# A change to a kernel

A Trainium2 kernel in raw Bass. Each change is traced through the code before it is run; then its result is given, and at the end why.

## The reference

~~~python
import numpy as np
import jax
import jax.numpy as jnp
def _softmax(x, axis=-1):
    return jax.nn.softmax(x, axis=axis)
def _gelu(x):
    return jax.nn.gelu(x, approximate=True)
def _silu(x):
    return jax.nn.silu(x)
def _sigmoid(x):
    return jax.nn.sigmoid(x)
def _layernorm(x, axis=-1, eps=1e-05):
    m = jnp.mean(x, axis=axis, keepdims=True)
    v = jnp.var(x, axis=axis, keepdims=True)
    return (x - m) / jnp.sqrt(v + eps)
def _scatter_add(tgt, idx, src, axis=0):
    return tgt.at[idx].add(src)
def _segment_sum(src, seg, n):
    return jax.ops.segment_sum(src, seg, n)
kernel_name = 'mk_xattn_ffn_d1_seqx_r8_110481'
def setup_inputs(seed: int=0):
    np.random.seed(seed)
    _w = jnp.asarray
    def _rec_inputs():
        import jax
        import jax.numpy as jnp
        _rk = jax.random.key(seed)
        x = -0.0005207 + 1.001 * jax.random.normal(jax.random.fold_in(_rk, 1), (2, 512, 128), jnp.float32)
        _lenS = 512 - jax.random.randint(jax.random.fold_in(_rk, 7), (2,), 0, max(1, 512 // 4) + 1, jnp.int32)
        _lenS2 = 77 - jax.random.randint(jax.random.fold_in(_rk, 8), (2,), 0, max(1, 77 // 4) + 1, jnp.int32)
        _ctx_1024P = jax.random.normal(jax.random.fold_in(_rk, 11), (2, 16, 128), jnp.float32)
        _ctx_1024c = jax.random.dirichlet(jax.random.fold_in(_rk, 511), 0.3 * jnp.ones((16,), jnp.float32), (2, 77))
        _ctx_1024t = jnp.einsum('bsk,bkd->bsd', _ctx_1024c, _ctx_1024P)
        _ctx_1024t = _ctx_1024t * jax.lax.rsqrt(jnp.mean(jnp.square(_ctx_1024t)) + 1e-12) * 0.953939
        ctx_1024 = 4.13588e-05 + 0.999923 * (_ctx_1024t + 0.3 * jax.random.normal(jax.random.fold_in(_rk, 611), (2, 77, 128), jnp.float32))
        return (x, ctx_1024)
    x, ctx_1024 = _rec_inputs()
    def _L0_xattn_setup():
        import jax, jax.numpy as jnp
        import numpy as np
        DIM = 128
        DIM_CTX = 128
        DIM_HEAD = 64
        HEADS = 16
        INNER = DIM_HEAD * HEADS
        EPS = 1e-05
        def _split_heads(t):
            b, n, _ = t.shape
            return t.reshape(b, n, HEADS, DIM_HEAD).transpose(0, 2, 1, 3)
        key = jax.random.key(seed)
        ks = jax.random.split(key, 6)
        b, n, m = (2, 128, 512)
        x = jax.random.normal(ks[0], (b, n, DIM), dtype=jnp.float32)
        context = jax.random.normal(ks[1], (b, m, DIM_CTX), dtype=jnp.float32)
        W_q = jax.random.normal(ks[2], (DIM, INNER), dtype=jnp.float32) * DIM ** (-0.5)
        W_kv = jax.random.normal(ks[3], (DIM_CTX, 2 * INNER), dtype=jnp.float32) * DIM_CTX ** (-0.5)
        W_out = jax.random.normal(ks[4], (INNER, DIM), dtype=jnp.float32) * INNER ** (-0.5)
        ln_gamma = jnp.ones((DIM,), dtype=jnp.float32)
        ln_beta = jnp.zeros((DIM,), dtype=jnp.float32)
        return {'x': x, 'context': context, 'W_q': W_q, 'W_kv': W_kv, 'W_out': W_out, 'ln_gamma': ln_gamma, 'ln_beta': ln_beta}
    _L0_xattn_all = _L0_xattn_setup()
    _L0_xattn_in = {k: v for k, v in _L0_xattn_all.items() if k in ('W_q', 'W_kv', 'W_out', 'ln_gamma', 'ln_beta')}
    del _L0_xattn_all
    def _L0_ffn_setup():
        import jax, jax.numpy as jnp
        import numpy as np
        D_MODEL = 128
        D_FF = 512
        NUM_EXPERTS = 8
        TOP_K = 2
        key = jax.random.key(seed)
        ks = jax.random.split(key, 9)
        s = 0.02
        x = jax.random.normal(ks[0], (2, 256, D_MODEL), dtype=jnp.float32)
        Wg = jax.random.normal(ks[1], (D_MODEL, NUM_EXPERTS), dtype=jnp.float32) * s
        bg = jnp.zeros((NUM_EXPERTS,), dtype=jnp.float32)
        W1 = jax.random.normal(ks[2], (NUM_EXPERTS, D_MODEL, D_FF), dtype=jnp.float32) * s
        b1 = jnp.zeros((NUM_EXPERTS, D_FF), dtype=jnp.float32)
        W3 = jax.random.normal(ks[3], (NUM_EXPERTS, D_MODEL, D_FF), dtype=jnp.float32) * s
        b3 = jnp.zeros((NUM_EXPERTS, D_FF), dtype=jnp.float32)
        W2 = jax.random.normal(ks[4], (NUM_EXPERTS, D_FF, D_MODEL), dtype=jnp.float32) * s
        b2 = jnp.zeros((NUM_EXPERTS, D_MODEL), dtype=jnp.float32)
        return {'x': x, 'Wg': Wg, 'bg': bg, 'W1': W1, 'b1': b1, 'W3': W3, 'b3': b3, 'W2': W2, 'b2': b2}
    _L0_ffn_all = _L0_ffn_setup()
    _L0_ffn_in = {k: v for k, v in _L0_ffn_all.items() if k in ('Wg', 'bg', 'W1', 'b1', 'W3', 'b3', 'W2', 'b2')}
    del _L0_ffn_all
    return {'x': x, 'ctx_1024': ctx_1024, 'L0_xattn_W_q': _L0_xattn_in['W_q'], 'L0_xattn_W_kv': _L0_xattn_in['W_kv'], 'L0_xattn_W_out': _L0_xattn_in['W_out'], 'L0_xattn_ln_gamma': _L0_xattn_in['ln_gamma'], 'L0_xattn_ln_beta': _L0_xattn_in['ln_beta'], 'L0_ffn_Wg': _L0_ffn_in['Wg'], 'L0_ffn_bg': _L0_ffn_in['bg'], 'L0_ffn_W1': _L0_ffn_in['W1'], 'L0_ffn_b1': _L0_ffn_in['b1'], 'L0_ffn_W3': _L0_ffn_in['W3'], 'L0_ffn_b3': _L0_ffn_in['b3'], 'L0_ffn_W2': _L0_ffn_in['W2'], 'L0_ffn_b2': _L0_ffn_in['b2']}
def reference(x, ctx_1024, L0_xattn_W_q, L0_xattn_W_kv, L0_xattn_W_out, L0_xattn_ln_gamma, L0_xattn_ln_beta, L0_ffn_Wg, L0_ffn_bg, L0_ffn_W1, L0_ffn_b1, L0_ffn_W3, L0_ffn_b3, L0_ffn_W2, L0_ffn_b2):
    import jax
    import jax.numpy as jnp
    def _L0_xattn_ref(x, context, W_q, W_kv, W_out, ln_gamma, ln_beta):
        import jax, jax.numpy as jnp
        import numpy as np
        DIM = 128
        DIM_CTX = 128
        DIM_HEAD = 64
        HEADS = 16
        INNER = DIM_HEAD * HEADS
        EPS = 1e-05
        def _split_heads(t):
            b, n, _ = t.shape
            return t.reshape(b, n, HEADS, DIM_HEAD).transpose(0, 2, 1, 3)
        scale = DIM_HEAD ** (-0.5)
        mu = jnp.mean(x, axis=-1, keepdims=True)
        var = jnp.mean(jnp.square(x - mu), axis=-1, keepdims=True)
        xn = (x - mu) * jax.lax.rsqrt(var + EPS) * ln_gamma + ln_beta
        q = _split_heads(xn @ W_q) * scale
        kv = context @ W_kv
        k, v = jnp.split(kv, 2, axis=-1)
        k = _split_heads(k)
        v = _split_heads(v)
        sim = jnp.einsum('bhid,bhjd->bhij', q, k)
        attn = jax.nn.softmax(sim, axis=-1)
        out = jnp.einsum('bhij,bhjd->bhid', attn, v)
        b_, h_, n_, d_ = out.shape
        out = out.transpose(0, 2, 1, 3).reshape(b_, n_, h_ * d_)
        return out @ W_out
    def _L0_ffn_ref(x, Wg, bg, W1, b1, W3, b3, W2, b2):
        import jax, jax.numpy as jnp
        import numpy as np
        D_MODEL = 128
        D_FF = 512
        NUM_EXPERTS = 8
        TOP_K = 2
        logits = x @ Wg + bg
        probs = jax.nn.softmax(logits, axis=-1)
        top_v, top_i = jax.lax.top_k(probs, TOP_K)
        top_v = top_v / (top_v.sum(axis=-1, keepdims=True) + 1e-06)
        onehot = jax.nn.one_hot(top_i, NUM_EXPERTS, dtype=x.dtype)
        combine = jnp.einsum('bsk,bske->bse', top_v, onehot)
        out = jnp.zeros_like(x)
        for e in range(NUM_EXPERTS):
            h = jax.nn.silu(x @ W1[e] + b1[e]) * (x @ W3[e] + b3[e])
            out = out + combine[..., e:e + 1] * (h @ W2[e] + b2[e])
        return out
    x = x + _L0_xattn_ref(_layernorm(x, axis=-1), ctx_1024, L0_xattn_W_q, L0_xattn_W_kv, L0_xattn_W_out, L0_xattn_ln_gamma, L0_xattn_ln_beta)
    x = x + _L0_ffn_ref(_layernorm(x, axis=-1), L0_ffn_Wg, L0_ffn_bg, L0_ffn_W1, L0_ffn_b1, L0_ffn_W3, L0_ffn_b3, L0_ffn_W2, L0_ffn_b2)
    return x
_drawn_inputs = setup_inputs
def setup_inputs(seed=0):
    import zlib
    import numpy as np
    out = dict(_drawn_inputs(seed))
    spreads = {'L0_xattn_ln_gamma': (1.0, 0.2),
     'L0_xattn_ln_beta': (0.0, 0.285),
     'L0_ffn_bg': (0.0, 0.1),
     'L0_ffn_b1': (0.0, 0.8),
     'L0_ffn_b3': (0.0, 0.8),
     'L0_ffn_b2': (0.0, 0.517)}
    factors = {'L0_ffn_W1': 7.125, 'L0_ffn_W3': 7.068, 'L0_ffn_W2': 6.473}
    for name, (base, spread) in spreads.items():
        noise = np.random.default_rng([zlib.crc32(name.encode()), seed]).standard_normal(out[name].shape)
        drawn = base * np.exp(spread * noise) if base else spread * noise
        out[name] = jnp.asarray(drawn.astype(out[name].dtype))
    for name, factor in factors.items():
        out[name] = (out[name] * factor).astype(out[name].dtype)
    return out
~~~

## The kernel

This version passes the check below. Parts that the changes do not touch are left out, as marked.

~~~python
from contextlib import ExitStack
import concourse.bass as bass
from concourse import mybir
F32 = mybir.dt.float32
F32R = mybir.dt.float32r
F16 = mybir.dt.float16
I32 = mybir.dt.int32
U32 = mybir.dt.uint32
ALU = mybir.AluOpType
ACT = mybir.ActivationFunctionType
AX = mybir.AxisListType
P = 128
BANK = 512
# ... lines 14 to 16 left out
def build(nc, x, ctx_in, w_q, w_kv, w_out, gamma, beta, w_g, b_g, w_1, b_1, w_3, b_3, w_2, b_2, out):
    B, S, D = x.shape
# ... lines 19 to 23 left out
    E = w_1.shape[0]
    FF = w_1.shape[2]
    FC = FF // P
    T = B * S // P
    TB = S // P
    HM = H * M
    CH = -(-HM // P)
    N = B * S
    SCALE = DH ** -0.5
    assert D == P and TB * P == BANK and E == 8
    ctx = ExitStack()
    with ctx:
        def sb(name, shape, dt=F32):
            return ctx.enter_context(nc.sbuf_tensor(name, shape, dt))
        def sem(name):
            return ctx.enter_context(nc.semaphore(name))
        psum = ctx.enter_context(nc.psum_tensor("psum", [P, 8, BANK], F32))
        NT = (2 * N - E) // P + E
# ... lines 42 to 47 stand in the diff
        x_sb = sb("x_sb", [P, T, P])
        ctx_sb = sb("ctx_sb", [M, B, P])
        wg_sb = sb("wg_sb", [P, E])
        bg_sb = sb("bg_sb", [P, E])
        early = sb("early", [P, 4 * INNER + PAIRS * P + 4 * PAIRS * B * M])
# ... lines 53 to 60 left out
        kT = early_part(PAIRS * B * M).rearrange("p (a m) -> p a m", a=PAIRS)
        vT = early_part(PAIRS * B * M).rearrange("p (a m) -> p a m", a=PAIRS)
        voT = early_part(B * HM).rearrange("p (b n) -> p b n", b=B)
        b13 = early[:, 0:2 * E * FF].rearrange("p (a e f) -> p a e f", a=2, e=E)
        b2 = early[:, 2 * E * FF:2 * E * FF + E * P].rearrange("p (e d) -> p e d", e=E)
# ... lines 66 to 70 left out
        ctxT = sb("ctxT", [P, B * M])
        g_room = sb("g_room", [P, 2 * B * HM])
        g_hi = g_room[:, 0:B * HM].rearrange("p (b n) -> p b n", b=B).bitcast(F32R)
        g_lo = g_room[:, B * HM:2 * B * HM].rearrange("p (b n) -> p b n", b=B).bitcast(F32R)
        vo = sb("vo", [P, B, CH, P])
# ... lines 76 to 78 left out
        xn = sb("xn", [P, T, P])
# ... lines 80 to 86 left out
        rowsum = sb("rowsum", [P, T, H])
        x2 = sb("x2", [P, T, P])
        xf = sb("xf", [P, T, P])
# ... lines 90 to 103 stand in the diff
        top_i = sb("top_i", [P, T, E], U32)
        mask = sb("mask", [P, T, K, E])
        sel = sb("sel", [P, T, E], F16)
        ranked = sb("ranked", [P, T, K, E])
        rank_i = sb("rank_i", [P, T, K], I32)
        floor_i = sb("floor_i", [P, T, K], I32)
        q_of = sb("q_of", [P, T, K])
        val = sb("val", [P, T, K])
        perm = sb("perm", [P, T, K, P], F16)
        padded = sb("padded", [P, E])
        low_pad = sb("low_pad", [P, E, E])
        base = sb("base", [P, E])
        based = sb("based", [P, T, K, E])
# ... lines 117 to 123 stand in the diff
        eid_f = sb("eid_f", [1, NT])
        eid = sb("eid", [1, NT], I32)
        shifted = sb("shifted", [P, T, E])
# ... lines 127 to 140 stand in the diff
        probT_room = probT[:, :, :, :].rearrange("p n c d -> p (n c d)")
# ... lines 142 to 148 stand in the diff
        ident_z = sem("ident_z")
        const_ok = sem("const_ok")
        pre_mm = sem("pre_mm")
# ... lines 152 to 168 left out
        G = len(groups)
# ... lines 170 to 179 left out
        idx_ok = sem("idx_ok")
        eid_ok = sem("eid_ok")
        row_ok = sem("row_ok")
        r_dve = sem("r_dve")
# ... lines 184 to 191 stand in the diff
        pre_ok = sem("pre_ok")
        silu_ok = sem("silu_ok")
        h_ok = sem("h_ok")
        ht_mm = sem("ht_mm")
        ht_ok = sem("ht_ok")
        y_mm = sem("y_mm")
# ... lines 198 to 206 stand in the diff
        h_groups = [(par, g) for g in kv_groups for par in range(2)]
        def head_cols(a, par, g):
            return a[:, :, (par * PAIRS + g.start) * M:(par * PAIRS + g.stop) * M]
        def bank_heads(bank, g):
            return bank[:, 0:len(g) * B * M].rearrange("p (b n) -> p b n", b=B)
# ... lines 212 to 214 left out
        xn_tiles = [range(0, 1), range(1, TB), range(TB, T)]
# ... lines 216 to 219 left out
        place = {key: n for n, key in enumerate(plan)}
# ... lines 221 to 223 left out
        halves = [range(0, TB), range(TB, T)]
        norms = [halves[0], halves[0], halves[1], halves[1], *groups]
        normed_by = [sum(len(g) for g in norms[:n + 1]) for n in range(len(norms))]
        vo_groups = [(b, range(i, min(i + 4, CH))) for b in range(B) for i in range(0, CH, 4)]
# ... lines 228 to 234 left out
        slot = {key: n for n, key in enumerate(stage)}
        OWN = {("voT", 4): 3, ("voT", 5): 4}
        bank_of, before, rotation = {}, {}, [7, 6]
# ... lines 238 to 241 left out
            before[key] = next((k for k in stage[:slot[key]][::-1] if bank_of[k] == bank_of[key]), None)
        XFT_BANK = [0, 2, 0, 2]
        LG_BANK = [1, 3, 1, 3]
# ... lines 245 to 251 stand in the diff
        def rows(c):
            return min(P, HM - c * P)
        block = ctx.enter_context(nc.Block())
        @block.sync
        def _(sp):
            x_v = x.rearrange("b (t p) d -> p (b t) d", p=P)
            sp.dma_start(x_sb[:, 0:TB, :], x_v[:, 0:TB, :]).then_inc(ld["x0"], 16)
            sp.dma_start(wkv_sb[:, 0:INNER], w_kv[:, 0:INNER]).then_inc(ld["wk"], 16)
            row = 0
            for src in (gamma.rearrange("(o p) -> o p", o=1), beta.rearrange("(o p) -> o p", o=1)):
                sp.dma_start(vec_rows[row:row + src.shape[0], :], src).then_inc(ld["vecs"], 16)
                row += src.shape[0]
            sp.dma_start(wkv_sb[:, INNER:2 * INNER], w_kv[:, INNER:2 * INNER]).then_inc(ld["wv"], 16)
            sp.dma_start(wout_sb, w_out.rearrange("(c p) d -> p c d", p=P)).then_inc(ld["wout"], 16)
            sp.dma_start(wg_sb[:, :], w_g[:, :]).then_inc(ld["router"], 16)
            sp.dma_start(bg_sb[:, :], b_g.partition_broadcast(P)).then_inc(ld["router"], 16)
            for e in range(E):
                sp.dma_start(w13[:, e, 0, :], w_1[e:e + 1, :, :].rearrange("a k n -> (a k) n")).then_inc(ld["experts"], 16)
                sp.dma_start(w13[:, e, 1, :], w_3[e:e + 1, :, :].rearrange("a k n -> (a k) n")).then_inc(ld["experts"], 16)
# ... lines 271 to 276 stand in the diff
                             src.rearrange("e f -> (e f)").partition_broadcast(P)).then_inc(ld["bias"], 16)
            sp.dma_start(early[:, 2 * E * FF:2 * E * FF + E * P],
                         b_2.rearrange("e d -> (e d)").partition_broadcast(P)).then_inc(ld["bias"], 16)
            for n, g in enumerate(groups):
# ... lines 281 to 300 stand in the diff
            pool.wait_ge(ident_z, 1)
            pool.affine_select(out=ident[:, :], in_=ident[:, :], compare_op=ALU.not_equal, fill=1.0,
                               base=0, pattern=[[-1, P]], channel_multiplier=1).then_inc(ident_ok, 1)
            pool.memset(neg_half[:, :], HALF_ROOT).then_inc(const_ok, 1)
            pool.memset(lower[:, :, :], 1.0).then_inc(const_ok, 1)
            pool.memset(before_me[:, :], 1.0).then_inc(const_ok, 1)
            pool.memset(count_init[:, :], 0.0).then_inc(const_ok, 1)
            pool.memset(zero_rows[:, :], 0.0).then_inc(zero_ok, 1)
            def other_constants():
                pool.wait_ge(const_ok, 4)
                pool.affine_select(out=lower[:, :, :], in_=lower[:, :, :], compare_op=ALU.is_gt, fill=0.0,
                                   base=0, pattern=[[1, E], [-1, E]], channel_multiplier=0).then_inc(const_ok, 1)
                pool.affine_select(out=before_me[:, :], in_=before_me[:, :], compare_op=ALU.is_gt, fill=0.0,
                                   base=0, pattern=[[1, P]], channel_multiplier=-1).then_inc(const_ok, 1)
                pool.memset(count_init[0:1, T * E:(T + 1) * E], 63.5).then_inc(const_ok, 1)
                pool.memset(ones[:, :], 1.0).then_inc(const_ok, 1)
# ... lines 317 to 324 stand in the diff
                pool.iota(row_base[:, :], pattern=[[0, 1]], base=PAD_ROW, channel_multiplier=1,
                          allow_small_or_imprecise_dtypes=True).then_inc(const_ok, 1)
                pool.iota(row_of[:, :, :], pattern=[[P, T], [N + P, K]], base=-PAD_ROW, channel_multiplier=1,
                          allow_small_or_imprecise_dtypes=True).then_inc(const_ok, 1)
            def rstd_step(n):
                tiles = slice(norms[n].start, norms[n].stop)
                pool.wait_ge(ln_mv, normed_by[n])
                pool.tensor_scalar(rstd[:, tiles], mv[:, tiles, 1], EPS, None, ALU.add).then_inc(ln_pool, 1)
                pool.wait_ge(ln_pool, 2 * n + 1)
                pool.tensor_tensor(rstd[:, tiles], rstd[:, tiles], neg_half[:, tiles], ALU.pow).then_inc(ln_pool, 1)
# ... lines 335 to 338 left out
            def add_x(t):
                pool.wait_ge(st_free, slot[("y", t)] + 1)
                pool.tensor_tensor(x2[:, t, :], x_sb[:, t, :], xf[:, t, :], ALU.add).then_inc(x2_ok, 1)
            for t in range(T):
                if t >= LAG_T:
                    add_x(t - LAG_T)
                if t - LAG_T == TB - 1:
                    rstd_step(4)
                pool.wait_ge(s_rcp, t + 1)
                pool.tensor_tensor(prob[:, t % NP_, :].rearrange("p (h m) -> p h m", h=H),
                                   prob[:, t % NP_, :].rearrange("p (h m) -> p h m", h=H),
                                   rowsum[:, t, :].rearrange("p (h o) -> p h o", o=1).broadcast_to([P, H, M]),
                                   ALU.mult).then_inc(s_norm, 1)
                if t == 0:
                    second = slice(TB, T)
                    pool.wait_ge(st_free, slot[("xnT", 2)] + 1)
                    pool.tensor_scalar(xn_hi[:, second, :], xnT[:, second, :], 1.0, 1.0, ALU.mult, ALU.mult).then_inc(xn_split, 1)
                    pool.wait_ge(xn_split, 1)
                    pool.tensor_tensor(xn_lo[:, second, :], xnT[:, second, :], xn_hi[:, second, :].bitcast(F32),
                                       ALU.subtract).then_inc(xn_ok[2], 1)
            add_x(T - LAG_T)
            for n in range(5, 4 + G):
                rstd_step(n)
# ... lines 362 to 378 stand in the diff
            for j in range(NT):
                if j + AHEAD < NT:
                    gather(j + AHEAD)
                scatter(j)
        @block.scalar
        def _(act):
            act.dma_start(ctx_sb[:, :, :], ctx_in.rearrange("b m d -> m b d")).then_inc(ld["ctx"], 16)
            act.dma_start(x_sb[:, TB:T, :], x.rearrange("b (t p) d -> p (b t) d", p=P)[:, TB:T, :]).then_inc(ld["x1"], 16)
            act.dma_start(wq_sb, w_q[:, :]).then_inc(ld["wq"], 16)
            def empty_xnT(n, bank):
                tiles = slice(xn_tiles[n].start, xn_tiles[n].stop)
                for dst in (xn_hi, xnT) if n < 2 else (xnT,):
                    ins = act.activation(dst[:, tiles, :], bank[:, 0:len(xn_tiles[n]) * P].rearrange("p (a d) -> p a d", d=P),
                                         ACT.Identity, scale=gamma_sb, bias=beta_sb)
                return ins
            for n, (kind, i) in enumerate(plan):
                bank = psum[:, n % PB, :]
                act.wait_ge(pre_mm, n + 1)
                if kind == "ctxT":
                    ins = act.activation(ctxT[:, :], bank[:, 0:B * M], ACT.Copy)
                elif kind == "vecs":
                    ins = act.activation(vecs[:, :], bank[:, 0:VECS], ACT.Copy)
                elif kind == "wqT":
                    ins = act.activation(wqT[:, 4 * i:4 * i + 4, :], bank.rearrange("p (a d) -> p a d", d=P), ACT.Copy)
                elif kind == "kT":
                    g = kv_groups[i]
                    ins = act.activation(kT[:, g.start:g.stop, :],
                                         bank[:, 0:len(g) * B * M].rearrange("p (a m) -> p a m", a=len(g)), ACT.Copy)
                elif kind == "xnT":
# ... lines 408 to 417 left out
            def empty_xfT(n):
                g = groups[n]
                act.wait_ge(xft_mm, n + 1)
                act.activation(xfT[:, 0:len(g) * P], psum[:, XFT_BANK[n], 0:len(g) * P], ACT.Copy).then_inc(xft_ok, 1)
# ... lines 422 to 448 left out
            for t in range(T):
                for i, g in enumerate(pt_groups):
# ... lines 451 to 460 left out
            for n in range(1, G):
                empty_xfT(n)
            act.wait_ge(shift_ok, 1)
            act.activation(expo[:, :, :], shifted[:, :, :], ACT.Exp).then_inc(expo_ok, 1)
            act.preload_act_table(ACT.Silu)
            def expert_xT(j):
                act.wait_ge(xt_mm, j + 1)
                if j >= 2:
                    act.wait_ge(up_mm, j - 1)
                act.activation(xt[:, j % 2, :], psum[:, 6, 0:P], ACT.Copy).then_inc(xt_ok, 1)
            expert_xT(0)
            for j in range(NT + 1):
                if j + 1 < NT:
                    expert_xT(j + 1)
                if j < NT:
                    act.wait_ge(pre_ok, j + 1)
                    if j >= 2:
                        act.wait_ge(h_ok, j - 1)
                    act.activation(silu[:, j % 2, :], pre[:, j % 3, 0, :], ACT.Silu).then_inc(silu_ok, 1)
                if j >= 1:
                    act.wait_ge(ht_mm, j)
                    if j >= 3:
# ... lines 483 to 488 stand in the diff
                bank = psum[:, n % PB, :]
                dve.wait_ge(pre_mm, n + 1)
                par, g = h_groups[i]
                dve.wait_ge(pre_act, empties(n, "a"))
                dve.scalar_tensor_tensor(
                    out=head_cols(g_lo, par, g), in0=bank_heads(bank, g), scalar=SCALE,
                    in1=head_cols(g_hi, par, g).bitcast(F32), op0=ALU.mult, op1=ALU.subtract).then_inc(pre_dve, 1)
            stat = [0]
            def ln_stats(src, tiles):
                for t in tiles:
                    dve.bn_stats(stats[:, t, :], src[:, t, :]).then_inc(ln_stat, 1)
                    stat[0] += 1
                for k, t in enumerate(tiles):
                    dve.wait_ge(ln_stat, stat[0] - len(tiles) + k + 1)
                    dve.bn_aggr(mv[:, t, :], stats[:, t, :]).then_inc(ln_mv, 1)
            def ln_apply(n, src, dst):
                dve.wait_ge(ln_pool, 2 * n + 2)
                for t in norms[n]:
                    dve.tensor_scalar(dst[:, t, :], src[:, t, :], mv[:, t, 0:1], rstd[:, t:t + 1],
                                      ALU.subtract, ALU.mult).then_inc(ln_out, 1)
            dve.wait_ge(ld["x0"], 16)
            ln_stats(x_sb, halves[0])
            ln_apply(0, x_sb, xn)
            dve.wait_ge(ln_out, TB)
            ln_stats(xn, halves[0])
            dve.wait_ge(ld["x1"], 16)
            ln_stats(x_sb, halves[1])
            ln_apply(1, xn, xn)
            ln_apply(2, x_sb, xn)
            for n, (kind, i) in enumerate(plan):
                if kind == "g":
                    copy_bank(n, kind, i)
                elif kind == "xnT":
                    if i == 1:
                        dve.wait_ge(ln_out, 3 * TB)
                        ln_stats(xn, halves[1])
                    tiles = slice(xn_tiles[i].start, xn_tiles[i].stop)
                    dve.wait_ge(pre_act, empties(n, "a"))
                    dve.tensor_tensor(xn_lo[:, tiles, :], xnT[:, tiles, :], xn_hi[:, tiles, :].bitcast(F32),
                                      ALU.subtract).then_inc(xn_ok[i], 1)
            def scores(t):
                return psum[:, 3 * (t % 2):3 * (t % 2) + 3, :].rearrange("p a n -> p (a n)")[:, 0:HM].rearrange("p (h m) -> p h m", h=H)
# ... lines 531 to 533 left out
            def sums(t):
                dve.wait_ge(s_exp, t + 1)
                dve.tensor_reduce(rowsum[:, t, :], heads(t), AX.X, ALU.add).then_inc(s_dve, 1)
                chain[0] += 1
                dve.wait_ge(s_dve, chain[0])
                dve.reciprocal(rowsum[:, t, :], rowsum[:, t, :]).then_inc(s_rcp, 1)
            for t in range(T):
                dve.wait_ge(s_mm, t + 1)
                dve.tensor_reduce(negmax[:, t, :], scores(t), AX.X, ALU.max, negate=True).then_inc(s_dve, 1)
# ... lines 543 to 546 left out
                dve.tensor_tensor(heads(t), scores(t),
                                  negmax[:, t, :].rearrange("p (h o) -> p h o", o=1).broadcast_to([P, H, M]),
                                  ALU.add).then_inc(s_sub, 1)
                if t == 0:
                    ln_apply(3, xn, xn)
                for k in {T - 3: [0], T - 2: [1], T - 1: [2, 3]}.get(t, []):
                    dve.wait_ge(x2_ok, k + 1)
                    ln_stats(x2, [k])
                if t >= 1:
# ... lines 556 to 562 stand in the diff
                ins.then_inc(r_dve, 1)
                route[0] += 1
                dve.wait_ge(r_dve, route[0])
            def late_stats(t):
                dve.wait_ge(x2_ok, t + 1)
                ln_stats(x2, [t])
            def add_direct(t):
                dve.wait_ge(*((y6_mm, 1) if t == T - 2 else (st_mm, slot[("y", t)] + 1)))
                dve.tensor_tensor(x2[:, t, :], x_sb[:, t, :], y_bank(t), ALU.add).then_inc(x2_ok, 1)
                late_stats(t)
            def top_two(n):
                g = groups[n]
                dve.wait_ge(lg_mm, n + 1)
                link(dve.tensor_tensor(lg[:, g.start:g.stop, :],
                                       psum[:, LG_BANK[n], 0:len(g) * E].rearrange("p (t e) -> p t e", e=E),
                                       bg_sb[:, :].rearrange("p (o e) -> p o e", o=1).broadcast_to([P, len(g), E]), ALU.add))
                for t in g:
                    ins = dve.max(top_v[:, t, :], lg[:, t, :])
                link(ins)
                for t in g:
                    ins = dve.max_index(top_i[:, t, :], top_v[:, t, :], lg[:, t, :])
                link(ins)
                for t in g:
                    ins = dve.tensor_tensor(mask[:, t, :, :],
                                            iota_e[:, :].rearrange("p (o e) -> p o e", o=1).broadcast_to([P, K, E]),
                                            top_i[:, t, 0:K].rearrange("p (k o) -> p k o", o=1).broadcast_to([P, K, E]),
                                            ALU.is_equal)
                link(ins)
                dve.tensor_tensor(sel[:, g.start:g.stop, :], mask[:, g.start:g.stop, 0, :], mask[:, g.start:g.stop, 1, :],
                                  ALU.add).then_inc(sel_ok, 1)
            def ranks(n):
                g = groups[n]
                dve.wait_ge(rk_mm, n + 1)
                for t in g:
                    ins = dve.tensor_tensor(ranked[:, t, :, :], mask[:, t, :, :],
                                            psum[:, RANK_BANK, t * E:(t + 1) * E].rearrange("p (o e) -> p o e", o=1)
                                            .broadcast_to([P, K, E]), ALU.mult)
                ins.then_inc(rk_read, 1)
                dve.wait_ge(rk_read, n + 1)
                with nc.allow_low_precision(reason="counts are whole numbers below 2048"):
                    link(dve.tensor_reduce(rank_i[:, g.start:g.stop, :], ranked[:, g.start:g.stop, :, :], AX.X, ALU.add))
                link(dve.tensor_scalar(floor_i[:, g.start:g.stop, :], rank_i[:, g.start:g.stop, :], -P, None, ALU.bitwise_and))
            def one_hots(n):
                g = groups[n]
                link(dve.tensor_tensor(q_of[:, g.start:g.stop, :], rank_i[:, g.start:g.stop, :], floor_i[:, g.start:g.stop, :],
                                       ALU.subtract))
                link(dve.tensor_tensor(val[:, g.start:g.stop, :], row_of[:, g.start:g.stop, :], q_of[:, g.start:g.stop, :],
                                       ALU.subtract))
                for t in g:
# ... lines 612 to 617 stand in the diff
            add_direct(6)
            ln_apply(5, x2, xf)
            ranks(0)
            ln_apply(6, x2, xf)
# ... lines 622 to 625 left out
            ln_apply(7, x2, xf)
# ... lines 627 to 631 left out
            totals = psum[:, RANK_BANK, T * E:(T + 1) * E]
            link(dve.tensor_scalar(padded[:, :], totals, ROUND_128, ROUND_128, ALU.add, ALU.subtract))
            link(dve.tensor_tensor(low_pad[:, :, :], lower[:, :, :],
                                   padded[:, :].rearrange("p (o e) -> p o e", o=1).broadcast_to([P, E, E]), ALU.mult))
            link(dve.tensor_reduce(base[:, :], low_pad[:, :, :], AX.X, ALU.add))
            link(dve.tensor_tensor(based[:, :, :, :].rearrange("p t k e -> p (t k) e"),
                                   mask[:, :, :, :].rearrange("p t k e -> p (t k) e"),
                                   base[:, :].rearrange("p (o e) -> p o e", o=1).broadcast_to([P, T * K, E]), ALU.mult))
            link(dve.tensor_reduce(start_of[:, :, :], based[:, :, :, :], AX.X, ALU.add))
            link(dve.tensor_tensor(start_of[:, :, :], start_of[:, :, :], floor_i[:, :, :], ALU.add))
            dve.tensor_tensor(tile_hit[:, :, :, :].rearrange("p t k j -> p (t k) j"),
                              iota_j[:, :].rearrange("p (o j) -> p o j", o=1).broadcast_to([P, T * K, NT]),
                              start_of[:, :, :].rearrange("p t (k o) -> p (t k) o", o=1).broadcast_to([P, T * K, NT]),
                              ALU.is_equal).then_inc(hit_ok, 1)
            dve.tensor_tensor(shifted[:, :, :], top_v[:, :, :], top_v[:, :, 0:1].broadcast_to([P, T, E]),
# ... lines 647 to 652 stand in the diff
            link(dve.tensor_reduce(eid_f[:, :], ended[:, :, :], AX.X, ALU.add))
# ... lines 654 to 663 stand in the diff
            def bias_up(j):
                expert[j] = dve.value_load(eid[0:1, j:j + 1], min_val=0, max_val=E - 1)
                dve.wait_ge(up_mm, j + 1)
                if j >= 3:
                    dve.wait_ge(h_ok, j - 2)
                    dve.wait_ge(silu_ok, j - 2)
                dve.tensor_tensor(pre[:, j % 3, :, :], psum[:, 2 * (j % 2):2 * (j % 2) + 2, :],
                                  b13[:, :, bass.ds(expert[j], 1), :].rearrange("p a e f -> p a (e f)"),
                                  ALU.add).then_inc(pre_ok, 1)
# ... lines 673 to 689 stand in the diff
                if j >= 2:
                    bias_down(j - 2)
                if j < NT:
                    dve.wait_ge(silu_ok, j + 1)
# ... lines 694 to 710 stand in the diff
                pe.matmul(dst, w_h, m_h, start=True, stop=False)
                pe.matmul(dst, w_l, m_h, start=False, stop=False)
                return pe.matmul(dst, w_h, m_l, start=False, stop=True)
            def open_pre(n):
# ... lines 715 to 718 left out
                return psum[:, n % PB, :]
            def both_parities(banks, g, done, left, right):
                for k, pair in enumerate(g):
                    for par in range(2):
                        r = slice(DH * par, DH * par + DH)
                        ins = pe.matmul(bank_heads(banks[par], g)[:, :, k * M:(k + 1) * M], left[r, pair, :],
                                        right[r, pair, :].rearrange("p (b m) -> p b m", b=B),
# ... lines 726 to 728 left out
            def tokens_T(n, bank):
                pe.wait_ge(ln_out, 2 * TB * (n // 2 + 1))
                for k, t in enumerate(xn_tiles[n]):
                    ins = pe.transpose(bank[:, k * P:(k + 1) * P], xn[:, t, :], ident[:, :])
                return ins
            pe.wait_ge(ident_ok, 1)
            def warm_up(n):
                for k in range(n):
                    pe.transpose(psum[:, PB - 1, 0:P], ident[:, :], ident[:, :])
            warm_up(10)
            for n, (kind, i) in enumerate(plan):
                if kind == "g":
# ... lines 741 to 746 left out
                if kind == "ctxT":
# ... lines 748 to 817 left out
            def value_chunks(i):
# ... lines 819 to 821 left out
                for k, c in enumerate(g):
                    ins = pe.transpose(bank[0:rows(c), k * P:(k + 1) * P], voT[:, b, c * P:c * P + rows(c)], ident[:, :])
                ins.then_inc(st_mm, 1)
            def tokens_xfT(n):
# ... lines 826 to 828 left out
                elif n >= 2:
                    pe.wait_ge(xft_ok, n - 1)
                pe.wait_ge(ln_out, 2 * T + g.stop)
                for k, t in enumerate(g):
                    ins = pe.transpose(psum[:, XFT_BANK[n], k * P:(k + 1) * P], xf[:, t, :], ident[:, :])
                ins.then_inc(xft_mm, 1)
            def logits(n):
# ... lines 836 to 839 left out
                for k, t in enumerate(g):
                    ins = pe.matmul(psum[:, LG_BANK[n], k * E:(k + 1) * E], xfT[:, k * P:(k + 1) * P], wg_sb[:, :],
                                    start=True, stop=True)
                ins.then_inc(lg_mm, 1)
            def count_ranks(n):
# ... lines 845 to 851 stand in the diff
                    pe.wait_ge(rk_read, n)
                for t in g:
                    pe.matmul(psum[:, RANK_BANK, (t + 1) * E:(T + 1) * E].rearrange("p (s e) -> p s e", e=E), ones[:, :],
                              sel[:, t:t + 1, :].broadcast_to([P, T - t, E]), start=False, stop=False, skip_group_check=True)
                    ins = pe.matmul(psum[:, RANK_BANK, t * E:(t + 1) * E], before_me[:, :], sel[:, t, :],
                                    start=False, stop=True, skip_group_check=True)
                ins.then_inc(rk_mm, 1)
            def slot_rows():
                pe.wait_ge(hit_ok, 1)
                for t in range(T):
                    if t >= T - 2:
                        pe.wait_ge(perm_ok, (t + 1) * K)
                    for k in range(K):
                        ins = pe.matmul(psum[:, IDX_BANK, 0:NT], perm[:, t, k, :], tile_hit[:, t, k, :],
                                        start=(t == 0 and k == 0), stop=(t == T - 1 and k == K - 1))
# ... lines 867 to 876 stand in the diff
                if j >= 2:
                    pe.wait_ge(pre_ok, j - 1)
                for a in range(2):
                    ins = pe.matmul(psum[:, 2 * (j % 2) + a, :], xt[:, j % 2, :],
                                    w13[:, bass.ds(expert[j], 1), a, :].rearrange("p e f -> p (e f)"), start=True, stop=True)
                ins.then_inc(up_mm, 1)
            def gate_T(j):
                pe.wait_ge(h_ok, j + 1)
                if j >= 2:
                    pe.wait_ge(ht_ok, j - 1)
                for c in range(FC):
                    ins = pe.transpose(psum[:, 4 + j % 2, c * P:(c + 1) * P], h[:, j % 2, c * P:(c + 1) * P], ident[:, :])
                ins.then_inc(ht_mm, 1)
            def down(j):
                pe.wait_ge(ht_ok, j + 1)
                if j >= 1:
                    pe.wait_ge(y_ok, j)
                for c in range(FC):
                    ins = pe.matmul(psum[:, 7, 0:P], hT[:, j % 2, c, :],
                                    w2[:, bass.ds(expert[j], 1), c, :].rearrange("p e d -> p (e d)"),
# ... lines 897 to 904 left out
            for t in range(T):
                pe.wait_ge(s_norm, t + 1)
                for i, g in enumerate(pt_groups):
# ... lines 908 to 911 left out
                    for k, c in enumerate(g):
                        ins = pe.transpose(bank[0:rows(c), k * P:(k + 1) * P], prob[:, t % NP_, c * P:c * P + rows(c)], ident[:, :])
# ... lines 914 to 972 left out
~~~

## The check

Each version is built for the chip and then run in the instruction-level simulator with its race detector on. The run must end, and the outputs must be finite and agree with the reference within bounds. A version can fail by a data race, a semaphore race, a deadlock, NaN or inf, wrong values, a read of memory that it has not written, or a refusal by the build. The simulator fills memory that was never written with NaN and refuses most reads of bytes that still belong to an earlier tile.

## Change 1, to the kernel above

~~~diff
--- before.py
+++ after.py
@@ -42,6 +42,7 @@
         K = 2
         PAD_ROW = N
         ROWS = 2 * N + P
+        XW = P + 1
         groups = [range(0, TB), range(TB, TB + 2), range(TB + 2, T - 1), range(T - 1, T)]
         ident = sb("ident", [P, P])
         neg_half = sb("neg_half", [P, T])
@@ -90,14 +91,13 @@
         xfT = sb("xfT", [P, TB * P])
         iota_e = sb("iota_e", [P, E])
         iota_j = sb("iota_j", [P, NT])
-        iota_pad = sb("iota_pad", [P, NT])
         iota_q = sb("iota_q", [P, P])
         row_of = sb("row_of", [P, T, K])
         row_base = sb("row_base", [P, 1])
         before_me = sb("before_me", [P, P], F16)
         ones = sb("ones", [P, P], F16)
         count_init = sb("count_init", [P, (T + 1) * E], F16)
-        zero_rows = sb("zero_rows", [P, P])
+        zero_rows = sb("zero_rows", [P, XW])
         lower = sb("lower", [P, E, E])
         lg = sb("lg", [P, T, E])
         top_v = sb("top_v", [P, T, E])
@@ -117,7 +117,7 @@
         start_of = sb("start_of", [P, T, K])
         tile_hit = sb("tile_hit", [P, T, K, NT], F16)
         idx = sb("idx", [P, NT], U32)
-        unused = sb("unused", [P, NT])
+        second = sb("second", [P, NT])
         out_row = sb("out_row", [P, NT], U32)
         ended = sb("ended", [1, NT, E])
         end_e = sb("end_e", [1, E])
@@ -127,14 +127,12 @@
         expo = sb("expo", [P, T, E])
         zsum = sb("zsum", [P, T])
         den = sb("den", [P, T])
-        gate_w = sb("gate_w", [P, T, K])
+        gate_w = sb("gate_w", [P, K, T])
         w13 = sb("w13", [P, E, 2, FF])
         w2 = sb("w2", [P, E, FC, P])
-        y_back = sb("y_back", [P, K, T, P])
-        xf_dram = nc.dram_tensor("xf_scratch", [ROWS, P], F32, kind="Internal")
-        y_dram = nc.dram_tensor("y_scratch", [ROWS + NT * P, P], F32, kind="Internal")
-        GR = 16
-        YR = 6
+        xf_dram = nc.dram_tensor("xf_scratch", [ROWS, XW], F32, kind="Internal")
+        acc_dram = nc.dram_tensor("acc_scratch", [N + P, P], F32, kind="Internal")
+        YR = 4
         prob_room = prob[:, :, :].rearrange("p n c -> p (n c)")
         pre = prob_room[:, 0:3 * 2 * FF].rearrange("p (n a f) -> p n a f", n=3, a=2)
         silu = prob_room[:, 3 * 2 * FF:4 * 2 * FF].rearrange("p (n f) -> p n f", n=2)
@@ -142,7 +140,7 @@
         h = probT_room[:, 0:2 * FF].rearrange("p (n f) -> p n f", n=2)
         hT = probT_room[:, 2 * FF:4 * FF].rearrange("p (n c d) -> p n c d", n=2, c=FC)
         xt = probT_room[:, 4 * FF:4 * FF + 2 * P].rearrange("p (n d) -> p n d", n=2)
-        xg = g_room[:, 0:GR * P].rearrange("p (n d) -> p n d", n=GR)
+        xg = g_room[:, 0:NT * XW].rearrange("p (n d) -> p n d", n=NT)
         y_sb = xnT[:, 0:YR, :]
         ld = {n: sem("ld_" + n) for n in ("x0", "x1", "ctx", "wq", "wk", "wv", "wout", "router", "vecs", "experts", "bias")}
         ident_ok = sem("ident_ok")
@@ -184,8 +182,10 @@
         zero_ok = sem("zero_ok")
         ones_ok = sem("ones_ok")
         xf_st = sem("xf_st")
-        xg_ok = [sem(f"xg_ok{n}") for n in range(GR)]
-        y_st = [sem(f"y_st{n}") for n in range(YR)]
+        xg_ok = [sem(f"xg_ok{n}") for n in range(NT)]
+        acc_st = sem("acc_st")
+        acc_init = sem("acc_init")
+        gate_ok = sem("gate_ok")
         xt_mm = sem("xt_mm")
         xt_ok = sem("xt_ok")
         up_mm = sem("up_mm")
@@ -198,9 +198,6 @@
         y_ok = sem("y_ok")
         shift_ok = sem("shift_ok")
         expo_ok = sem("expo_ok")
-        back = [sem(f"back{n}") for n in range(B)]
-        half_sum = sem("half_sum")
-        o_ok = sem("o_ok")
         stored = sem("stored")
         PER = BANK // (B * M)
         kv_groups = [range(i, min(i + PER, PAIRS)) for i in range(0, PAIRS, PER)]
@@ -245,7 +242,6 @@
         RANK_BANK, IDX_BANK = 4, 5
         def y_bank(t):
             return psum[:, IDX_BANK, 0:P] if t == T - 2 else stage_bank(("y", t))[:, 0:P]
-        OUT_PARTS = [slice(0, 2), slice(2, 4), slice(4, 6), slice(6, 8)]
         assert T == 8
         def stage_bank(key):
             return psum[:, bank_of[key], :]
@@ -271,6 +267,7 @@
                 sp.dma_start(w2[:, e, :, :], w_2[e:e + 1, :, :].rearrange("a (c k) n -> k (a c) n", k=P)).then_inc(ld["experts"], 16)
             sp.wait_ge(zero_ok, 1)
             sp.dma_start(xf_dram[PAD_ROW:PAD_ROW + P, :], zero_rows[:, :]).then_inc(xf_st, 16)
+            sp.dma_start(acc_dram[N:N + P, :], zero_rows[:, 0:P]).then_inc(acc_init, 16)
             sp.wait_ge(st_free, slot[("vo", len(vo_groups) - 1)] + 1)
             for a, src in enumerate((b_1, b_3)):
                 sp.dma_start(early[:, a * E * FF:(a + 1) * E * FF],
@@ -281,20 +278,20 @@
                 sp.wait_ge(ln_out, 2 * T + g.stop)
                 for k in range(K):
                     row = k * (N + P) + g.start * P
-                    sp.dma_start(xf_dram[row:row + len(g) * P, :].rearrange("(t p) d -> p t d", p=P),
+                    sp.dma_start(xf_dram[row:row + len(g) * P, 0:P].rearrange("(t p) d -> p t d", p=P),
                                  xf[:, g.start:g.stop, :]).then_inc(xf_st, 16)
-            for s in range(YR):
-                sp.wait_ge(y_st[s], 16 * len(range(s, NT, YR)))
-            for b in range(B):
+                sp.dma_start(acc_dram[g.start * P:g.stop * P, :].rearrange("(t p) d -> p t d", p=P),
+                             x2[:, g.start:g.stop, :]).then_inc(acc_init, 16)
+            sp.wait_ge(gate_ok, 1)
+            with nc.allow_non_contiguous_dma(reason="one gate for each row"):
                 for k in range(K):
-                    row = k * (N + P) + b * BANK
-                    sp.dma_start(y_back[:, k, b * TB:(b + 1) * TB, :],
-                                 y_dram[row:row + BANK, :].rearrange("(t p) d -> p t d", p=P)).then_inc(back[b], 16)
-            out_v = out.rearrange("b (t p) d -> p (b t) d", p=P)
-            for n, tiles in enumerate(OUT_PARTS):
-                sp.wait_ge(o_ok, tiles.stop)
-                sp.dma_start(out_v[:, tiles, :], xn[:, tiles, :]).then_inc(stored, 16)
-            sp.wait_ge(stored, 16 * len(OUT_PARTS))
+                    row = k * (N + P)
+                    sp.dma_start(xf_dram[row:row + N, P:P + 1].rearrange("(t p) d -> p t d", p=P),
+                                 gate_w[:, k, :].rearrange("p (t o) -> p t o", o=1)).then_inc(xf_st, 16)
+            sp.wait_ge(acc_st, 16 * NT)
+            out_v = out.rearrange("b n d -> (b n) d")
+            sp.dma_start(out_v[0:BANK, :], acc_dram[0:BANK, :]).then_inc(stored, 16)
+            sp.wait_ge(stored, 32)
         @block.gpsimd
         def _(pool):
             pool.memset(ident[:, :], 0.0).then_inc(ident_z, 1)
@@ -317,8 +314,6 @@
                 pool.iota(iota_e[:, :], pattern=[[1, E]], base=0, channel_multiplier=0,
                           allow_small_or_imprecise_dtypes=True).then_inc(const_ok, 1)
                 pool.iota(iota_j[:, :], pattern=[[P, NT]], base=0, channel_multiplier=0,
-                          allow_small_or_imprecise_dtypes=True).then_inc(const_ok, 1)
-                pool.iota(iota_pad[:, :], pattern=[[P, NT]], base=ROWS - PAD_ROW, channel_multiplier=0,
                           allow_small_or_imprecise_dtypes=True).then_inc(const_ok, 1)
                 pool.iota(iota_q[:, :], pattern=[[1, P]], base=0, channel_multiplier=0,
                           allow_small_or_imprecise_dtypes=True).then_inc(const_ok, 1)
@@ -362,17 +357,18 @@
             def gather(j):
                 if j == 0:
                     pool.wait_ge(idx_ok, 1)
-                    pool.wait_ge(xf_st, 16 * (1 + K * G))
-                elif j >= GR:
-                    pool.wait_ge(xt_mm, j - GR + 1)
-                pool.indirect_dma_start(xg[:, j % GR, :], None, xf_dram[:, :],
-                                        bass.IndirectOffsetOnAxis(ap=idx[:, j:j + 1], axis=0)).then_inc(xg_ok[j % GR], 16)
+                    pool.wait_ge(xf_st, 16 * (1 + K * G + K))
+                pool.indirect_dma_start(xg[:, j, :], None, xf_dram[:, :],
+                                        bass.IndirectOffsetOnAxis(ap=idx[:, j:j + 1], axis=0)).then_inc(xg_ok[j], 16)
             def scatter(j):
                 pool.wait_ge(y_ok, j + 1)
                 if j == 0:
                     pool.wait_ge(row_ok, 1)
-                pool.indirect_dma_start(y_dram[:, :], bass.IndirectOffsetOnAxis(ap=out_row[:, j:j + 1], axis=0),
-                                        y_sb[:, j % YR, :], None).then_inc(y_st[j % YR], 16)
+                    pool.wait_ge(acc_init, 16 * (1 + G))
+                else:
+                    pool.wait_ge(acc_st, 16 * j)
+                pool.indirect_dma_start(acc_dram[:, :], bass.IndirectOffsetOnAxis(ap=out_row[:, j:j + 1], axis=0),
+                                        y_sb[:, j % YR, :], None, compute_op=ALU.add).then_inc(acc_st, 16)
             AHEAD = 8
             for j in range(AHEAD):
                 gather(j)
@@ -483,6 +479,8 @@
                         act.wait_ge(y_mm, j - 2)
                     act.activation(hT[:, (j - 1) % 2, :, :], psum[:, 4 + (j - 1) % 2, :].rearrange("p (c d) -> p c d", c=FC),
                                    ACT.Copy).then_inc(ht_ok, 1)
+            act.wait_ge(acc_st, 16 * NT)
+            act.dma_start(out.rearrange("b n d -> (b n) d")[BANK:N, :], acc_dram[BANK:N, :]).then_inc(stored, 16)
         @block.vector
         def _(dve):
             def copy_bank(n, kind, i):
@@ -556,7 +554,7 @@
                     sums(t - 1)
             ln_apply(4, x2, xf)
             sums(T - 1)
-            dve.wait_ge(const_ok, 14)
+            dve.wait_ge(const_ok, 13)
             dve.wait_ge(ld["router"], 32)
             route = [0]
             def link(ins):
@@ -612,6 +610,14 @@
                     for k in range(K):
                         dve.tensor_scalar(perm[:, t, k, :], iota_q[:, :], q_of[:, t, k:k + 1], val[:, t, k:k + 1],
                                           ALU.is_equal, ALU.mult).then_inc(perm_ok, 1)
+            def gates():
+                dve.wait_ge(expo_ok, 1)
+                link(dve.tensor_reduce(zsum[:, :], expo[:, :, :], AX.X, ALU.add))
+                link(dve.tensor_tensor(den[:, :], expo[:, :, 0], expo[:, :, 1], ALU.add))
+                link(dve.scalar_tensor_tensor(out=den[:, :], in0=zsum[:, :], scalar=1e-6, in1=den[:, :], op0=ALU.mult, op1=ALU.add))
+                link(dve.reciprocal(den[:, :], den[:, :]))
+                dve.tensor_tensor(gate_w[:, :, :], expo[:, :, 0:K].rearrange("p t k -> p k t"),
+                                  den[:, :].rearrange("p (o t) -> p o t", o=1).broadcast_to([P, K, T]), ALU.mult).then_inc(gate_ok, 1)
             late_stats(4)
             top_two(0)
             late_stats(5)
@@ -647,6 +653,7 @@
                               ALU.subtract).then_inc(shift_ok, 1)
             one_hots(2)
             one_hots(3)
+            gates()
             link(dve.tensor_tensor(end_e[:, :], base[0:1, :], padded[0:1, :], ALU.add))
             link(dve.tensor_tensor(ended[:, :, :], iota_j[0:1, :].rearrange("p (j o) -> p j o", o=1).broadcast_to([1, NT, E]),
                                    end_e[:, :].rearrange("p (o e) -> p o e", o=1).broadcast_to([1, NT, E]), ALU.is_ge))
@@ -654,10 +661,9 @@
             dve.tensor_scalar(eid[:, :], eid_f[:, :], float(E - 1), None, ALU.min).then_inc(eid_ok, 1)
             dve.wait_ge(idx_mm, 1)
             dve.tensor_scalar(idx[:, :], psum[:, IDX_BANK, 0:NT], row_base[:, 0:1], None, ALU.add).then_inc(idx_ok, 1)
-            link(dve.scalar_tensor_tensor(out=unused[:, :], in0=psum[:, IDX_BANK, 0:NT], scalar=0.0, in1=iota_pad[:, :],
-                                          op0=ALU.is_equal, op1=ALU.mult))
-            dve.scalar_tensor_tensor(out=out_row[:, :], in0=psum[:, IDX_BANK, 0:NT], scalar=row_base[:, 0:1], in1=unused[:, :],
-                                     op0=ALU.add, op1=ALU.add).then_inc(row_ok, 1)
+            dve.wait_ge(idx_ok, 1)
+            link(dve.tensor_scalar(second[:, :], idx[:, :], float(N + P), -float(N + P), ALU.is_ge, ALU.mult))
+            dve.tensor_tensor(out_row[:, :], idx[:, :], second[:, :], ALU.add).then_inc(row_ok, 1)
             dve.wait_ge(eid_ok, 1)
             dve.wait_ge(ld["bias"], 48)
             expert = {}
@@ -673,17 +679,9 @@
             def bias_down(j):
                 dve.wait_ge(y_mm, j + 1)
                 if j >= YR:
-                    dve.wait_ge(y_st[j % YR], 16 * (j // YR))
-                dve.tensor_tensor(y_sb[:, j % YR, :], psum[:, 7, 0:P],
-                                  b2[:, bass.ds(expert[j], 1), :].rearrange("p e d -> p (e d)"), ALU.add).then_inc(y_ok, 1)
-            def gates():
-                dve.wait_ge(expo_ok, 1)
-                link(dve.tensor_reduce(zsum[:, :], expo[:, :, :], AX.X, ALU.add))
-                link(dve.tensor_tensor(den[:, :], expo[:, :, 0], expo[:, :, 1], ALU.add))
-                link(dve.scalar_tensor_tensor(out=den[:, :], in0=zsum[:, :], scalar=1e-6, in1=den[:, :], op0=ALU.mult, op1=ALU.add))
-                link(dve.reciprocal(den[:, :], den[:, :]))
-                link(dve.tensor_tensor(gate_w[:, :, :], expo[:, :, 0:K],
-                                       den[:, :].rearrange("p (t o) -> p t o", o=1).broadcast_to([P, T, K]), ALU.mult))
+                    dve.wait_ge(acc_st, 16 * (j - YR + 1))
+                dve.scalar_tensor_tensor(out=y_sb[:, j % YR, :], in0=b2[:, bass.ds(expert[j], 1), :].rearrange("p e d -> p (e d)"),
+                                         scalar=xg[:, j, P:P + 1], in1=psum[:, 7, 0:P], op0=ALU.mult, op1=ALU.add).then_inc(y_ok, 1)
             for j in range(NT + 2):
                 if j < NT:
                     bias_up(j)
@@ -694,17 +692,8 @@
                     dve.wait_ge(pre_ok, j + 1)
                     if j >= 2:
                         dve.wait_ge(ht_mm, j - 1)
-                    dve.tensor_tensor(h[:, j % 2, :], silu[:, j % 2, :], pre[:, j % 3, 1, :], ALU.mult).then_inc(h_ok, 1)
-                if j == 4:
-                    gates()
-            for t in range(T):
-                if t % TB == 0:
-                    dve.wait_ge(back[t // TB], 16 * K)
-                dve.scalar_tensor_tensor(out=x2[:, t, :], in0=y_back[:, 0, t, :], scalar=gate_w[:, t, 0:1], in1=x2[:, t, :],
-                                         op0=ALU.mult, op1=ALU.add).then_inc(half_sum, 1)
-                dve.wait_ge(half_sum, t + 1)
-                dve.scalar_tensor_tensor(out=xn[:, t, :], in0=y_back[:, 1, t, :], scalar=gate_w[:, t, 1:2], in1=x2[:, t, :],
-                                         op0=ALU.mult, op1=ALU.add).then_inc(o_ok, 1)
+                    dve.scalar_tensor_tensor(out=h[:, j % 2, :], in0=silu[:, j % 2, :], scalar=xg[:, j, P:P + 1],
+                                             in1=pre[:, j % 3, 1, :], op0=ALU.mult, op1=ALU.mult).then_inc(h_ok, 1)
         @block.tensor
         def _(pe):
             def mm3(dst, w_h, w_l, m_h, m_l):
@@ -845,7 +834,7 @@
                 g = groups[n]
                 pe.wait_ge(sel_ok, n + 1)
                 if n == 0:
-                    pe.wait_ge(const_ok, 14)
+                    pe.wait_ge(const_ok, 13)
                     pe.matmul(psum[:, RANK_BANK, 0:(T + 1) * E], ones[:, :], count_init[:, :], start=True, stop=False,
                               skip_group_check=True)
                 else:
@@ -867,10 +856,10 @@
                 ins.then_inc(idx_mm, 1)
             expert = {}
             def expert_xT(j):
-                pe.wait_ge(xg_ok[j % GR], 16 * (j // GR + 1))
+                pe.wait_ge(xg_ok[j], 16)
                 if j >= 1:
                     pe.wait_ge(xt_ok, j)
-                pe.transpose(psum[:, 6, 0:P], xg[:, j % GR, :], ident[:, :]).then_inc(xt_mm, 1)
+                pe.transpose(psum[:, 6, 0:P], xg[:, j, 0:P], ident[:, :]).then_inc(xt_mm, 1)
             def up(j):
                 expert[j] = pe.value_load(eid[0:1, j:j + 1], min_val=0, max_val=E - 1)
                 pe.wait_ge(xt_ok, j + 1)
~~~

### Trace

1. Hunks in order.
- `XW = P + 1` = 129. `iota_pad` is removed; `zero_rows` becomes [128, 129]; `unused` becomes `second`.
- `gate_w` becomes [P, K, T]; `xf_dram` is [2176, 129]; `acc_dram` [1152, 128] replaces `y_dram` and `y_back`; YR = 4.
- `xg` holds NT slots of 129 in `g_room`, one `xg_ok` each. New semaphores are `acc_st`, `acc_init` and `gate_ok`; `y_st`, `back`, `half_sum`, `o_ok` and `OUT_PARTS` go.
- SP zeroes the pad rows of `acc_dram`, stores `x2` into it, writes the gate column of `xf_dram`, and stores the first half of `out`.
- Pool has one iota fewer; gathers wait for a new `xf_st` count; scatters accumulate with `compute_op=ALU.add`.
- ACT stores the second half of `out`.
- DVE and PE wait for `const_ok` 13. `gates()` moves earlier, `out_row` is recomputed, the gate enters `h` and `y_sb`, and the final combine goes.
- PE transposes `xg[:, j, 0:P]` after `xg_ok[j]` reaches 16.

2. Sizes. N = 1024, T = 8, G = 4, NT = (2048 − 8)//128 + 8 = 23. `xg` needs 23 × 129 = 2967 floats; `g_room` has 2 × 2 × 1232 = 4928, so it fits. Semaphores: 23 + 3 new against 16 + 6 + 2 + 2 removed, net zero. SBUF shrinks by `y_back`.

3. Is `const_ok` 13 the full count? Four memsets give 4, two `affine_select` give 6, two memsets give 8. The iotas `iota_e`, `iota_j`, `iota_q`, `row_base` and `row_of` give 13. With `iota_pad` it was 14, matching the old constant.

4. `xf_st`. One pad DMA, K × G = 8 row DMAs and K = 2 gate DMAs make 11. The gather waits for `16 * (1 + K * G + K)` = 176, the total, so only all DMAs together meet it. Coverage: rows 0–1023 and 1152–2175 get columns 0–127 from `xf` and column 128 from `gate_w`; rows 1024–1151 get all 129 columns of zeros. No gathered byte is unwritten.

5. The gate DMA. The destination is [128, 8, 1] with 4-byte runs, the source `gate_w[:, k, :]` is [128, 8, 1]: 1024 descriptors, far below the 65,535 per engine. It carries an explicit allowance for non-contiguity. It follows `sp.wait_ge(gate_ok, 1)`, and `gate_ok` hangs on the single instruction that writes `gate_w`. Each element is named once, and column 128 is disjoint from the `xf` columns.

6. Can `gates()` now deadlock? It waits for `expo_ok`. ACT gives that after `act.wait_ge(shift_ok, 1)`, and DVE raised `shift_ok` before `one_hots(2)`. Earlier ACT work, `empty_xfT(1..3)`, needs `xft_mm`, which needs `ln_out` counts that DVE raised by `ln_apply(7)`. SP reaches `gate_ok` after the bias loads and the group stores, which need only `st_free` and `ln_out`. DVE waits for `ld["bias"]` later. There is no cycle. Values: `expo[:, :, 0:K]` permuted to [P, K, T] times `den` broadcast over K gives e_k / (e0 + e1 + 1e-6·Z), the reference's renormalised weight. The links order the chain.

7. SP now reads `x2`. Group n waits for `ln_out` ≥ 2T + g.stop: 20, 22, 23, 24. Those increments come from `ln_apply(4..7, x2, xf)`, which read `x2` after `ln_stats` waited on `x2_ok`. So the writes of `x2`, by pool or DVE, precede the DMA. With the final combine removed, nothing printed writes `x2` afterwards. `acc_init` gets 1 + 4 DMAs = 80, and scatter 0 waits for `16 * (1 + G)` = 80.

8. `out_row`. `idx` = PSUM + `row_base` (1024 + p). A used slot holds `val` = row − 1024 − q, so `idx` = 128t + 1152k + p_token; an unused slot gives 1024 + p. `second` is −1152 where `idx` ≥ 1152, else 0. So k = 0 gives the token row, k = 1 gives the same token row, and padding gives 1024–1151, inside the 1152 rows. `dve.wait_ge(idx_ok, 1)` orders the read of `idx`, and the link orders `second`. The U32 input is converted to fp32, exact below 2^24; the passing path already wrote U32 from fp32 here, and the sums are non-negative whole numbers.

9. Are indices unique within one scatter? The Trainium skill, DMA: Bandwidth & Descriptors, warns that an index repeated in one accumulating scatter loses additions. A tile belongs to one expert, since `padded` rounds each count up to 128. A token's two choices are different experts, so a token occurs once per tile. Padding rows 1024 + p differ by partition. The indices are unique.

10. Accumulation order. The same page says an accumulating DMA must wait for earlier accesses of its bytes, and that it must come from GpSimd, which it does. Scatter 1 waits for `acc_st` ≥ 16, scatter 11 for 176, scatter 22 for 352. Only one scatter is in flight, so each multiple of 16 is met by one set of increments. Interleaved gathers use their own semaphores. SP and ACT wait for 368, the total.

11. `y_sb` slots. `bias_down(4)` writes slot 0 after `acc_st` ≥ 16, scatter 0 complete; j = 11 writes slot 3 after 128, scatter 7; j = 22 writes slot 2 after 304, scatter 18. Each is the previous reader of the slot. Scatter j − 4 needs `y_ok` j − 3 and earlier scatters (scatter 0 also `row_ok` and `acc_init`), so the chain advances.

12. The riskiest new read: DVE takes `xg[:, j, P:P + 1]` as a scalar, yet never waits on `xg_ok[j]`. Is it ordered? PE waits `xg_ok[j]` ≥ 16, transposes and raises `xt_mm`; ACT waits `xt_mm` j + 1 and raises `xt_ok`; `up(j)` waits `xt_ok` j + 1 and raises `up_mm`; `bias_up(j)` has `dve.wait_ge(up_mm, j + 1)`. Both reads come later on DVE. No slot is rewritten, so the removed `xt_mm` wait in `gather` guarded nothing that remains.

13. `xg` now spans floats 0–2966 instead of 0–2047, reaching into `g_lo` at 2464. The score matmuls that read `g_hi` and `g_lo` are in omitted lines. Every gather follows `pool.wait_ge(idx_ok, 1)`, which follows `idx_mm` from PE's `slot_rows`, and also pool's waits on `s_rcp` up to 8, which descend from `s_mm` of the last tile. The writers of `g_lo` precede those scores.

14. Operands and values. For `h`: both tensors and the scalar are SBUF from partition 0; (silu × gate) × pre. For `y_sb`: one PSUM input as `in1`, b2 × gate + PSUM, which equals gate × (h W2 + b2). Padding slots have gate 0 and finite values, so they add zero. `out` = x2 + both contributions. The waits on `y_mm` and `y_ok` for bank 7 are unchanged.

15. Output. SP copies rows 0–511 and ACT rows 512–1023, DRAM to DRAM, each after all scatters. `stored` receives 16 + 16, and `sp.wait_ge(stored, 32)` covers both.

16. Weighing. No count disagrees, no cycle appears, and the arithmetic matches the reference. The remaining risk lies in how the build and the race detector treat the single-element gate DMA and the accumulating scatter; the printed lines show no fault in either. The riskiest new access is DVE's read of the gate column of `xg`, closed by `dve.wait_ge(up_mm, j + 1)`. The version is expected to pass.

Verdict before the run: it passes the check (chance of passing: 72 in 100).

### Result

The version passed the check. It also gave the right result on a Trainium2 chip.

## Why change 1 passed

A near version produced NaN or inf:

~~~text
NonfiniteError: xf_scratch has 384 nan elements, 2.272727272727273% of the runs that the gather moves
~~~

From that version to this one:

~~~diff
--- before.py
+++ after.py
@@ -43,5 +43,5 @@
         PAD_ROW = N
         ROWS = 2 * N + P
-        XW = P + 4
+        XW = P + 1
         groups = [range(0, TB), range(TB, TB + 2), range(TB + 2, T - 1), range(T - 1, T)]
         ident = sb("ident", [P, P])
~~~

The easiest place to break was the widened scratch row. The gather reads whole rows, `xg[:, j, :]` from `xf_dram[:, :]`, so every one of the `XW` columns of an indexed row must have a writer. Token rows have two: the `xf` stores fill `0:P`, and the gate DMAs fill `P:P + 1`. Together these cover 129 columns, exactly `XW = P + 1`. The pad rows are filled to full width from `zero_rows`, shaped `[P, XW]`. The wait `pool.wait_ge(xf_st, 16 * (1 + K * G + K))`, 176, holds the first gather until all 11 DMAs have landed.

The near version had `XW = P + 4`, 132 columns, which leaves columns 129 to 131 of token rows unwritten. The deciding rule comes from the check and the message: unwritten memory holds NaN, and NaN moved by a gather is reported. The numbers agree: 128 rows × 3 columns = 384 elements, and 384 of 128 × 132 = 16,896 is 2.27%. That fits one gather whose 128 slots all hold token rows, likely gather 0.

The printed lines use only columns `0:P` and `P:P + 1` of `xg`, so the three extra columns would likely not reach the output on a chip (not run).

The trace in hindsight. The forecast was right. Step 4 decided it by listing the writers of all 129 columns: "No gathered byte is unwritten." Steps 2, 6, 7 and 13 rested partly on left-out lines: HM = 1232 needs H and M, and the score matmuls, the order around `ln_apply(7)` and other writers of `x2` are not all printed. Step 8 leaned partly on the passing code for the U32 write. The build, the simulator and the correct chip result settle step 16's doubts about the single-element gate DMA and the accumulating scatter for this version and these inputs.

To carry over. When a DRAM scratch row is widened and an indirect gather moves whole rows, add up the column ranges written for each kind of row and compare the sum with the row width; spare columns without a writer travel with the gather.
